# A change to a kernel

A Trainium2 kernel in Tile. Each change is traced through the code before it is run; then its result is given, and at the end why.

## The inputs

From the reference program:

~~~python
kernel_name = 'mk_hybrid_d1_jaxref_r4_9d0803'
~~~

The reference program's inputs, by name, type and shape:

~~~text
L0_attn_a_x: float32 [2, 2048, 256]
L0_attn_a_Wq: float32 [256, 256]
L0_attn_a_bq: float32 [256]
L0_attn_a_Wk: float32 [256, 64]
L0_attn_a_bk: float32 [64]
L0_attn_a_Wv: float32 [256, 64]
L0_attn_a_bv: float32 [64]
L0_attn_a_Wo: float32 [256, 256]
L0_attn_a_bo: float32 [256]
L0_attn_b_Wq: float32 [256, 256]
L0_attn_b_Wk: float32 [256, 256]
L0_attn_b_Wv: float32 [256, 256]
L0_attn_b_Wo: float32 [256, 256]
L0_attn_b_Wg1: float32 [256, 16]
L0_attn_b_Wg2: float32 [16, 256]
L0_attn_b_ln_w: float32 [256]
L0_attn_b_ln_b: float32 [256]
L0_ffn_cn_w1: float32 [256, 256]
L0_ffn_cn_b1: float32 [256]
L0_ffn_cn_w2: float32 [256, 128]
L0_ffn_cn_b2: float32 [128]
L0_ffn_cn_w3: float32 [128, 64]
L0_ffn_cn_b3: float32 [64]
L0_ffn_cn_w4: float32 [64, 1]
L0_ffn_cn_b4: float32 [1]
L0_ffn_gc_w1: float32 [256, 128]
L0_ffn_gc_b1: float32 [128]
L0_ffn_gc_w2: float32 [128, 64]
L0_ffn_gc_b2: float32 [64]
L0_ffn_gc_w3: float32 [64, 1]
L0_ffn_gc_b3: float32 [1]
L0_ffn_adaptive_range: float32 [1]
~~~

## The kernel

This version passes the check below. Parts that the changes do not touch are left out, as marked.

~~~python
from contextlib import ExitStack
import numpy as np
import concourse.bass as bass
import concourse.tile as tile
from concourse import mybir
from concourse._compat import with_exitstack
F32 = mybir.dt.float32
F32R = mybir.dt.float32r
AF = mybir.ActivationFunctionType
ALU = mybir.AluOpType
AX = mybir.AxisListType
PSUM = bass.MemoryType.PSUM
P = 128
B, N, D = 2, 2048, 256
T = B * N
BLK = 512
NB = T // BLK
BPB = N // BLK
KB = N // P
HD = 16
KV = 4
G = 4
EPS = 1e-5
def _columns(parts):
    at, off = {}, 0
    for name, width in parts:
        at[name] = (off, off + width)
        off += width
    return at, off
_CONST, _NCONST = _columns(
    [
        ("ident", P), ("mean", P), ("ones", P), ("rot", P), ("triu", P), ("diag", P), ("sel", KV),
        ("even", 1), ("odd", 1), ("sign", 1), ("mhalf", 4), ("cols", 2 * D), ("cos", N), ("sin", N),
    ]
)
_WA, _NWA = _columns(
    [
        ("wk", 2 * P), ("bk", 1), ("wv", 2 * P), ("bv", P), ("wq", 2 * G * P), ("bq", G),
        ("wo", G * D), ("bo", 2),
    ]
)
_WF, _NWF = _columns(
    [
        ("w1", 2 * D), ("w2", 2 * P), ("w3", 64), ("w4", P), ("b1", 2), ("b2", 1), ("b3", 1), ("b4", 1),
        ("g1", 2 * P), ("g2", 64), ("g3", P), ("gb1", 1), ("gb2", 1), ("gb3", 1), ("range", 1),
    ]
)
_WB, _NWB = _columns(
    [
        ("wq", 2 * D), ("wk", 2 * D), ("wv", 2 * D), ("wo", 2 * D), ("wg1", 2 * HD), ("wg2", D),
        ("lnw", 2), ("lnb", 2),
    ]
)
def _interleave(gens):
    gens = list(gens)
    while gens:
        gens = [g for g in gens if next(g, "end") != "end"]
def _staggered(gens):
    live, waiting = [], list(gens)
    while live or waiting:
        if waiting:
            live.append(waiting.pop(0))
        live = [g for g in live if next(g, "end") != "end"]
@with_exitstack
def tile_hybrid(ctx: ExitStack, tc: tile.TileContext, x: bass.AP, consts: bass.AP, wa_d: bass.AP, wf_d: bass.AP, wb_d: bass.AP, out: bass.AP):
    nc = tc.nc
    mm = nc.tensor.matmul
    keep = ctx.enter_context(tc.tile_pool(name="keep", bufs=1))
# ... lines 69 to 74 stand in the diff
        return t[:rows, at[name][0] : at[name][1]]
    ident, mean_w, ones = const("ident"), const("mean"), const("ones")
    sign = const("sign")
    def blk(t, j):
# ... lines 79 to 95 stand in the diff
            for t in range(4):
                nc.tensor.transpose(tr[:, t * P : (t + 1) * P], z[:, t, c * P : (c + 1) * P], ident)
            evacuate(c, tr)
# ... lines 99 to 105 stand in the diff
            pick = hold.tile([P, P], F32R, name="a_pick")
            wvb = hold.tile([P, _WA["wq"][0] - _WA["wv"][0]], F32, name="wvb")
            wk = hold.tile([P, 2, 64], F32, name="a_wk")
            wq = hold.tile([P, 2, D], F32, name="a_wq")
            wo = hold.tile([P, 2, D], F32, name="a_wo")
            bk = hold.tile([64, 1], F32, name="a_bk")
            bq = hold.tile([P, 2], F32, name="a_bq")
            bo = hold.tile([P, 2], F32, name="a_bo")
            bo_row = hold.tile([P, D], F32, name="a_bo_row")
            wv, bv = wvb[:, 0 : 2 * P].rearrange("p (c m) -> p c m", c=2), wvb[:, 2 * P :]
            sb = st.enter_context(tc.tile_pool(name="a_sb", bufs=2))
            dram = st.enter_context(tc.tile_pool(name="a_dram", bufs=2, space=bass.MemoryType.DRAM))
            pss = st.enter_context(tc.tile_pool(name="a_s", bufs=3, space=PSUM))
            psp = st.enter_context(tc.tile_pool(name="a_p", bufs=4, space=PSUM))
            pav = st.enter_context(tc.tile_pool(name="a_av", bufs=1, space=PSUM))
            def setup():
                wkb = sb.tile([P, 2 * P], F32, tag="pb", name="wkb", bufs=1)
                wqb = sb.tile([P, 2 * G * P], F32, tag="oc", name="wqb", bufs=1)
                for t, first in ((wkb, "wk"), (wqb, "wq"), (wvb, "wv")):
                    at = _WA[first][0]
                    nc.scalar.dma_start(t, wa_d[:, at : at + t.shape[1]])
                for to, of in ((wk, wkb), (wq, wqb)):
                    nc.vector.tensor_copy(
                        to.rearrange("p c (h x) -> p (c h) x", x=HD),
                        of.rearrange("p (h x) -> p h x", x=32)[:, :, 0:HD],
                    )
            def rows():
                dbq = wa_d[:, slice(*_WA["bq"])].rearrange("p (m e) -> p m e", e=2)
                dwo = wa_d[:, slice(*_WA["wo"])].rearrange("p (m e d) -> p m e d", e=2, d=D)
                heads = [(32 * r, e, 64 * e + 16 * r) for r in range(KV) for e in range(2)]
                for r in range(KV):
                    nc.gpsimd.dma_start(bk[16 * r : 16 * r + 16, :], wa_d[32 * r : 32 * r + 16, slice(*_WA["bk"])])
                for of, e, to in heads:
                    nc.gpsimd.dma_start(bq[to : to + 16, :], dbq[of : of + 16, :, e])
                yield
                for of, e, to in heads:
                    nc.sync.dma_start(wo[to : to + 16, :, :], dwo[of : of + 16, :, e, :])
                nc.sync.dma_start(bo, wa_d[:, slice(*_WA["bo"])])
                db = sb.tile([P, 2, P], F32, tag="pb", name="a_db", bufs=1)
                for c in range(2):
                    nc.vector.tensor_scalar(db[:, c, :], ident, bo[:, c : c + 1], None, ALU.mult)
                pb = psp.tile([P, BLK], F32, tag="p", name="a_pb")
                mm(pb[:, 0:D], ones, db.rearrange("p c f -> p (c f)"), start=True, stop=True)
                nc.vector.tensor_copy(bo_row, pb[:, 0:D])
                yield
            def spread(to, of, queues):
                n = 0
                for r in range(KV):
                    for c, half in enumerate(of):
                        at = 64 * (r % 2) + 16 * c
                        queues[n % len(queues)].dma_start(
                            to[r // 2][at : at + 16, :].bitcast(F32), half[16 * r : 16 * r + 16, :]
                        )
                        n += 1
            def arrive(j):
                b, t0 = j // BPB, (j % BPB) * BLK
                nc.sync.dma_start(tokens(j), x[b, t0 : t0 + BLK, :].rearrange("(t p) d -> p t d", p=P))
            def load(j, ld, more):
                next(more, None)
                z = ld.tile([P, 4, D], F32, tag="z", name=f"z{j}")
                normalize(z, lambda t: xs[:, 4 * j + t, :], ld, f"a{j}")
                yield
                zb = ld.tile([P, 2, BLK], F32, tag="zb", name=f"zb{j}")
                turn(
                    z, lambda c: psp.tile([P, BLK], F32, tag="p", name=f"tr{j}_{c}"),
                    lambda c, tr: nc.scalar.copy(zb[:, c, :], tr),
                )
                yield
                pk = psp.tile([P, BLK], F32, tag="p", name=f"pk{j}")
                for c in range(2):
                    mm(pk[0:64, :], wk[:, c, :], zb[:, c, :], start=(c == 0), stop=(c == 1))
                kf = ld.tile([64, BLK], F32, tag="kf", name=f"kf{j}", bufs=1)
                nc.scalar.activation(kf, pk[0:64, :], AF.Identity, bias=bk)
                kh = ld.tile([64, BLK], F32R, tag="kh", name=f"kh{j}", bufs=1)
                nc.vector.tensor_copy(kh, kf)
                nc.gpsimd.tensor_tensor(kf, kf, kh.bitcast(F32), ALU.subtract)
                spread(
                    [kP[p][:, j * BLK : (j + 1) * BLK] for p in range(2)], [kh.bitcast(F32)] * 2 + [kf] * 2,
                    [nc.sync, nc.gpsimd, nc.scalar] if j < BPB else [nc.sync],
                )
                yield
# ... lines 187 to 218 left out
            def largest():
                for u, (j, g) in enumerate(units):
# ... lines 221 to 223 left out
                    def step(kb, qi, r):
                        s = pss.tile([P, BLK], F32, tag="s", name=f"s{u}_{kb}_{qi}_{r}")
                        row = slice(64 * (r % 2), 64 * (r % 2) + 64)
# ... lines 227 to 257 left out
            def finish(u, av):
# ... lines 259 to 267 left out
                oc, sums = outs[j]
                ds, dr = (dram.tile([KV, BLK], F32, tag=t, name=f"{t}{u}") for t in ("ds", "dr"))
                nc.sync.dma_start(ds, avs[16:P:32, :])
                rs = sb.tile([P, 16], F32, tag="rs", name=f"rs{u}")
# ... lines 272 to 287 left out
                if g == G - 1:
                    for t in range(4):
                        po = psp.tile([P, BLK], F32, tag="p", name=f"po{j}_{t}")
# ... lines 291 to 299 left out
            def spaced(gens, every):
                live, waiting, n = [], list(gens), 0
                while live or waiting:
                    if waiting and n % every == 0:
                        live.append(waiting.pop(0))
                    live = [g for g in live if next(g, "end") != "end"]
# ... lines 306 to 317 left out
            for j in range(1, NB):
                arrive(j)
            steps = 0
            for n, _ in enumerate(spaced((load(j, ld, iter(())) for j in range(BPB)), 3)):
# ... lines 322 to 328 left out
            rest = spaced((load(j, ld, more) for j in range(BPB, NB)), 3)
# ... lines 330 to 337 left out
            av, last, done = None, None, iter(())
            def weigh(u, kb, es):
                for r in range(KV):
                    mm(
                        av[32 * r : 32 * r + 32, :], vA[:, units[u][0] // BPB * KB + kb, 32 * r : 32 * r + 32], es[r],
                        start=(kb == 0), stop=(kb == KB - 1),
                    )
            for u, kb in ((u, kb) for u in range(len(units)) for kb in range(KB)):
                qP, mrow = queries[u], mrows[u % 2]
                k0 = units[u][0] // BPB * N + kb * P
                t, es = [], []
                def score(r):
                    row = slice(64 * (r % 2), 64 * (r % 2) + 64)
                    t.append(psp.tile([P, BLK], F32, tag="p", name=f"p{u}_{kb}_{r}"))
                    mm(t[r], kP[r // 2][row, k0 : k0 + P], qP[r // 2][row, :], start=True, stop=False)
                def shift(r):
                    row = slice(64 * (r % 2), 64 * (r % 2) + 64)
                    mm(t[r], pick[row, :], mrow[r // 2][row, :], start=False, stop=True)
                def exp(r):
                    es.append(sb.tile([P, BLK], F32, tag="e", name=f"e{u}_{kb}_{r}", bufs=8))
                    nc.scalar.activation(es[r], t[r], AF.Exp, scale=1.0 / HD**0.5)
                ready = list(later)
                later.clear()
                next(ahead, None)
                next(ahead, None)
                score(0)
                score(1)
                shift(0)
                shift(1)
                exp(0)
                exp(1)
                if kb == 1:
                    next(done, None)
                score(2)
                next(ahead, None)
                score(3)
                shift(2)
                next(ahead, None)
                shift(3)
                exp(2)
                exp(3)
                for f in ready:
                    f()
                if last is not None:
                    if last[1] == 0:
                        av = pav.tile([P, BLK], F32, tag="av", name=f"av{last[0]}")
                    weigh(*last)
                    if last[1] == KB - 1:
                        done = finish(last[0], av)
                last = u, kb, es
                if kb > 1:
                    next(done, None)
                if kb == 4 and u + 2 < len(units):
                    project(u + 2)
                if kb % 2 == 0 and rest is not None and next(rest, "end") == "end":
                    rest = None
                    loads.close()
                    late = ctx.enter_context(tc.tile_pool(name="late", bufs=1, side="right"))
                    for n, (name, of) in enumerate((("wf", wf_d), ("wb", wb_d))):
                        weights[name] = late.tile([P, of.shape[1]], F32, name=name)
                        nc.sync.dma_start(weights[name], of)
                    for name in ("w4", "b3"):
                        at = slice(*_WF[name])
                        nc.sync.dma_start(weights["wf"][64:P, at], wf_d[0:64, at])
# ... lines 402 to 408 stand in the diff
        w3 = view(wf, _WF, "w3")
        w4, b3 = view(wf, _WF, "w4"), view(wf, _WF, "b3")
        b1, b2 = view(wf, _WF, "b1"), view(wf, _WF, "b2")
        g1 = view(wf, _WF, "g1").rearrange("p (c m) -> p c m", c=2)
        g2, g3 = view(wf, _WF, "g2"), view(wf, _WF, "g3", 64)
        with ExitStack() as st:
# ... lines 415 to 422 stand in the diff
            nc.vector.tensor_scalar(hb4, view(wf, _WF, "b4"), 0.5, None, ALU.mult)
            hgb3 = hold.tile([P, 1], F32, name=f"f{n}_hgb3")
            nc.vector.tensor_scalar(hgb3, view(wf, _WF, "gb3"), 0.5, None, ALU.mult)
            beta = hold.tile([P, 1], F32, name=f"f{n}_beta")
# ... lines 427 to 442 stand in the diff
                nc.vector.tensor_reduce(gm, part[:, :, b * BPB : (b + 1) * BPB], AX.X, ALU.add)
                nc.vector.tensor_scalar(gm, gm, 1.0 / N, None, ALU.mult)
                p1 = bank(f"p1{t}")
                for c in range(2):
                    mm(p1[:, 0:1], g1[:, c, :], gm[:, c : c + 1], start=(c == 0), stop=(c == 1))
                h1 = hold.tile([P, 1], F32, name=f"gh1{t}")
                nc.scalar.activation(h1, p1[:, 0:1], AF.Gelu, bias=view(wf, _WF, "gb1"))
                yield
                p2 = bank(f"p2{t}")
                mm(p2[0:64, 0:1], g2, h1, start=True, stop=True)
                h2 = hold.tile([64, 1], F32, name=f"gh2{t}")
                nc.scalar.activation(h2, p2[0:64, 0:1], AF.Gelu, bias=view(wf, _WF, "gb2", 64))
                yield
                p3 = bank(f"p3{t}")
                mm(p3[:, 0:1], g3, h2, start=True, stop=True)
                tg = hold.tile([P, 1], F32, name=f"tg{t}")
                nc.scalar.activation(tg, p3[:, 0:1], AF.Tanh, bias=hgb3, scale=0.5)
                alphas[b] = hold.tile([P, 1], F32, name=f"alpha{t}")
                nc.vector.tensor_scalar(alphas[b], tg, 0.7, view(wf, _WF, "range"), ALU.mult, ALU.mult)
                nc.vector.tensor_scalar(alphas[b], alphas[b], 0.1, sign, ALU.add, ALU.mult)
                yield
# ... lines 464 to 470 stand in the diff
                        q1 = bank(f"q1{t}_{e}_{m}")
                        for c in range(2):
                            mm(q1, w1[:, c, m * P : (m + 1) * P], zs[e][:, c, :], start=(c == 0), stop=(c == 1))
                        nc.scalar.activation(a1[e][:, m, :], q1, AF.Gelu, bias=b1[:, m : m + 1])
                yield
                a2 = [sb.tile([P, BLK], F32, tag="a2", name=f"a2{t}_{e}", bufs=4) for e in range(2)]
                for e in range(2):
                    q2 = bank(f"q2{t}_{e}")
                    for c in range(2):
                        mm(q2, w2[:, c, :], a1[e][:, c, :], start=(c == 0), stop=(c == 1))
                    nc.scalar.activation(a2[e], q2, AF.Gelu, bias=b2)
                yield
                q3 = bank(f"q3{t}")
                for e in range(2):
                    mm(q3[64 * e : 64 * e + 64, :], w3, a2[e], start=True, stop=True)
                a3 = sb.tile([P, BLK], F32, tag="a3", name=f"a3{t}", bufs=2)
                nc.scalar.activation(a3, q3, AF.Gelu, bias=b3)
                yield
                q4 = [bank(f"q4{t}_{e}") for e in range(2)]
                for e in range(2):
                    row = slice(64 * e, 64 * e + 64)
                    mm(q4[e], w4[row, :], a3[row, :], start=True, stop=True)
                for e in range(2):
                    tt = sb.tile([P, BLK], F32, tag="tt", name=f"tt{t}_{e}")
                    nc.scalar.activation(tt, q4[e], AF.Tanh, bias=hb4, scale=0.5)
                    cs = sb.tile([P, BLK], F32, tag="cs", name=f"cs{t}_{e}")
                    nc.vector.tensor_scalar(cs, tt, beta, alphas[js[e] // BPB], ALU.mult, ALU.add)
                    z = zs[e]
                    t0 = sb.tile([P, BLK], F32, tag="t0", name=f"t0{t}_{e}")
                    t1 = sb.tile([P, BLK], F32, tag="t1", name=f"t1{t}_{e}")
                    nc.vector.tensor_tensor(t0, cs, z[:, 1, :], ALU.mult)
                    nc.gpsimd.tensor_tensor(t1, cs, z[:, 0, :], ALU.mult)
                    nc.vector.tensor_tensor(z[:, 0, :], z[:, 0, :], t0, ALU.add)
                    nc.gpsimd.tensor_tensor(z[:, 1, :], z[:, 1, :], t1, ALU.subtract)
                yield
                if i < 2:
                    return
                for e in range(2):
                    j = js[e]
                    for h in range(2):
                        tr = bank(f"tr{t}_{e}_{h}")
                        for q in range(2):
                            at = slice((2 * h + q) * P, (2 * h + q + 1) * P)
                            for c in range(2):
                                nc.tensor.transpose(tr[:, q * D + c * P : q * D + (c + 1) * P], zs[e][:, c, at], ident)
                        half = tokens(j)[:, 2 * h : 2 * h + 2, :]
                        nc.vector.tensor_tensor(half, half, tr.rearrange("p (q d) -> p q d", q=2), ALU.add)
                    if store:
                        s0 = (j % BPB) * BLK
                        nc.sync.dma_start(
# ... lines 521 to 549 stand in the diff
                for m in range(2):
                    p = bank(f"p{name}_{m}")
# ... lines 552 to 621 stand in the diff
                        at = slice((2 * h + t) * P, (2 * h + t + 1) * P)
                        for c in range(2):
# ... lines 624 to 676 stand in the diff
                    for t in range(2):
# ... lines 678 to 710 stand in the diff
    a["ident"] = np.eye(P)
    a["mean"] = np.full((P, P), 1.0 / D)
    a["ones"] = np.ones((P, P))
    rot = np.zeros((P, P))
    for m in range(P):
        if m % HD < HD // 2:
            rot[m + HD // 2, m] = -1.0
        else:
            rot[m - HD // 2, m] = 1.0
    a["rot"] = rot
    a["triu"] = np.triu(np.ones((P, P)))
    a["diag"] = f[:, None] // HD == f[None, :] // HD
    a["sel"] = f[:, None] == 32 * np.arange(KV)[None, :] + HD
    a["even"] = ((f // HD) % 2 == 0)[:, None]
    a["odd"] = ((f // HD) % 2 == 1)[:, None]
    a["sign"] = np.where(f < 64, 1.0, -1.0)[:, None]
    a["mhalf"] = np.full((P, 4), -0.5)
    d = (np.arange(D) // HD) % 2
    a["cols"] = np.broadcast_to(np.concatenate([d == 0, d == 1])[None, :], (P, 2 * D))
    freq = np.float32(1.0) / np.float32(10000.0) ** (np.arange(0, HD, 2, dtype=np.float32) / np.float32(HD))
    ang = (np.arange(N, dtype=np.float32)[None, :] * freq[:, None]).astype(np.float64)
    a["cos"] = np.cos(ang)[f % (HD // 2)]
    a["sin"] = np.sin(ang)[f % (HD // 2)]
    return _pack(a, _CONST, _NCONST)
def _pack(arrays, at, width):
    got = np.zeros((P, width), np.float32)
    for name, (lo, hi) in at.items():
        a = arrays[name]
        got[: a.shape[0], lo:hi] = a
    return got
def _rows(w):
    return w.reshape(-1, P, w.shape[1]).transpose(1, 0, 2).reshape(P, -1)
def _column(b):
    return b.reshape(-1, P).T
def _spread(w):
    w = w.reshape(*w.shape[:-1], -1, HD)
    return np.concatenate([w, np.zeros_like(w)], axis=-1).reshape(*w.shape[:-2], -1)
def _heads(w):
    return w.reshape(*w.shape[:-1], KV, G, HD).swapaxes(-3, -2).reshape(w.shape)
def kernel(**inputs):
    import concourse.bacc as bacc
    from concourse.bass_utils import run_bass_kernel_spmd
    i = {k: np.asarray(v) for k, v in inputs.items()}
    a = {k[len("L0_attn_a_") :]: v for k, v in i.items() if k.startswith("L0_attn_a_")}
    b = {k[len("L0_attn_b_") :]: v for k, v in i.items() if k.startswith("L0_attn_b_")}
    f = {k[len("L0_ffn_") :]: v for k, v in i.items() if k.startswith("L0_ffn_")}
    def with_ones(v):
        v = _spread(v).copy()
        v[HD::32] = 1.0
# ... lines 760 to 762 left out
    wa = {
        "wk": _rows(_spread(a["Wk"])),
        "bk": with_ones(a["bk"])[:, None],
        "wv": _rows(_spread(a["Wv"])),
        "bv": everywhere(with_ones(a["bv"])),
        "wq": _rows(_spread(_heads(a["Wq"]))),
        "bq": _column(_spread(_heads(a["bq"]))),
        "wo": _rows(_spread(a["Wo"].T).T),
        "bo": _column(a["bo"]),
    }
    wf = {
# ... lines 774 to 776 left out
        "g1": _rows(f["gc_w1"]), "g2": f["gc_w2"], "g3": np.broadcast_to(f["gc_w3"], (64, P)),
# ... lines 778 to 780 left out
    wb = {
        "wq": _rows(b["Wq"]), "wk": _rows(b["Wk"]), "wv": _rows(b["Wv"]), "wo": _rows(b["Wo"]),
        "wg1": _rows(b["Wg1"]), "wg2": b["Wg2"], "lnw": _column(b["ln_w"]), "lnb": _column(b["ln_b"]),
    }
    arrays = {
# ... lines 786 to 789 left out
        "in_wb": _pack(wb, _WB, _NWB),
    }
    nc = bacc.Bacc("TRN2", target_bir_lowering=False, num_devices=1)
    args = [
        nc.dram_tensor(name, v.shape, mybir.dt.from_np(v.dtype), kind="ExternalInput").ap() for name, v in arrays.items()
    ]
    args.append(nc.dram_tensor("out", (B, N, D), F32, kind="ExternalOutput").ap())
# ... lines 797 to 800 left out
~~~

## The check

Each version is built for the chip and then run in the instruction-level simulator with its race detector on. The run must end, and the outputs must be finite and agree with the reference within bounds. A version can fail by a data race, a semaphore race, a deadlock, NaN or inf, wrong values, a read of memory that it has not written, or a refusal by the build. The simulator fills memory that was never written with NaN and refuses most reads of bytes that still belong to an earlier tile. Tile gives a tile its slot at its first write; tiles of one tag take their slots in the order in which the code first writes them, while other ready work may be reordered; a deadlock over slots is found when the kernel is built.

## Change 1, to the kernel above

~~~diff
--- before.py
+++ after.py
@@ -69,6 +69,7 @@
     small = keep.tile([P, _CONST["cos"][0]], F32, name="small")
     weights = {}
     xs = keep.tile([P, T // P, D], F32, name="xs")
+    zq = keep.tile([P, 2, T], F32, name="zq")
     def const(name):
         return small[:, _CONST[name][0] : _CONST[name][1]]
     def view(t, at, name, rows=P):
@@ -79,17 +80,26 @@
         return t[:, :, j * BLK : (j + 1) * BLK]
     def tokens(j):
         return xs[:, 4 * j : 4 * j + 4, :]
-    def normalize(z, of, sb, name):
+    def statistics(of, sb, name, eps=EPS):
         st = sb.tile([P, 4, 6], F32, tag="ln_st", name=f"st_{name}")
         mv = sb.tile([P, 4, 2], F32, tag="ln_mv", name=f"mv_{name}")
         for t in range(4):
             nc.vector.bn_stats(st[:, t, :], of(t))
             nc.vector.bn_aggr(mv[:, t, :], st[:, t, :])
         rs = sb.tile([P, 4], F32, tag="ln_rs", name=f"rs_{name}")
-        nc.vector.tensor_scalar(rs, mv[:, :, 1], EPS, None, ALU.add)
+        nc.vector.tensor_scalar(rs, mv[:, :, 1], eps, None, ALU.add)
         nc.gpsimd.tensor_tensor(rs, rs, const("mhalf"), ALU.pow)
+        return mv, rs
+    def normalize(z, of, sb, name, on_act=False):
+        mv, rs = statistics(of, sb, name)
+        if on_act:
+            nb = sb.tile([P, 4], F32, tag="ln_nb", name=f"nb_{name}")
+            nc.vector.scalar_tensor_tensor(nb, mv[:, :, 0], -1.0, rs, ALU.mult, ALU.mult)
         for t in range(4):
-            nc.vector.tensor_scalar(z[:, t, :], of(t), mv[:, t, 0:1], rs[:, t : t + 1], ALU.subtract, ALU.mult)
+            if on_act:
+                nc.scalar.activation(z[:, t, :], of(t), AF.Identity, bias=nb[:, t : t + 1], scale=rs[:, t : t + 1])
+            else:
+                nc.vector.tensor_scalar(z[:, t, :], of(t), mv[:, t, 0:1], rs[:, t : t + 1], ALU.subtract, ALU.mult)
     def turn(z, bank, evacuate):
         for c in range(2):
             tr = bank(c)
@@ -99,7 +109,7 @@
     def attention_a():
         with ExitStack() as st:
             hold = st.enter_context(tc.tile_pool(name="a_hold", bufs=1))
-            qT = hold.tile([P, 2, T], F32, name="a_qT")
+            qT = zq
             kP = [hold.tile([P, T], F32R, name=f"a_kP{p}") for p in range(2)]
             vA = hold.tile([P, T // P, P], F32, name="a_v")
             mrows = [[hold.tile([P, BLK], F32R, name=f"a_m{i}_{p}") for p in range(2)] for i in range(2)]
@@ -402,7 +412,18 @@
             weigh(*last)
             for _ in finish(last[0], av):
                 pass
-    def ffn(n, store):
+    def ffn_norm(n, j, sb, bank, part):
+        z = sb.tile([P, 4, D], F32, tag="zt", name=f"zt{n}_{j}", bufs=2)
+        normalize(z, lambda t: xs[:, 4 * j + t, :], sb, f"f{n}_{j}", on_act=True)
+        yield
+        turn(
+            z, lambda c: bank(f"ztr{n}_{j}_{c}"),
+            lambda c, tr: nc.scalar.activation(
+                zq[:, c, j * BLK : (j + 1) * BLK], tr, AF.Copy, accum_out=part[:, c, j : j + 1]
+            ),
+        )
+        yield
+    def ffn(n, part, store, extra):
         wf = weights["wf"]
         w1 = view(wf, _WF, "w1").rearrange("p (c m) -> p c m", c=2)
         w2 = view(wf, _WF, "w2").rearrange("p (c m) -> p c m", c=2)
@@ -415,8 +436,6 @@
             hold = st.enter_context(tc.tile_pool(name=f"f{n}_hold", bufs=1, reuse_waits="tile"))
             sb = st.enter_context(tc.tile_pool(name=f"f{n}_sb", bufs=3, reuse_waits="tile"))
             ps = st.enter_context(tc.tile_pool(name=f"f{n}_ps", bufs=8, space=PSUM, reuse_waits="tile"))
-            zT = hold.tile([P, 2, T], F32, name=f"f{n}_zT")
-            part = hold.tile([P, 2, NB], F32, name=f"f{n}_part")
             def bank(name):
                 return ps.tile([P, BLK], F32, tag="ps", name=name)
             hb4 = hold.tile([P, 1], F32, name=f"f{n}_hb4")
@@ -427,16 +446,7 @@
             nc.vector.tensor_scalar(beta, view(wf, _WF, "range"), 0.3, sign, ALU.mult, ALU.mult)
             alphas = {}
             def norm(j):
-                z = sb.tile([P, 4, D], F32, tag="zt", name=f"zt{n}_{j}", bufs=2)
-                normalize(z, lambda t: xs[:, 4 * j + t, :], sb, f"f{n}_{j}")
-                yield
-                turn(
-                    z, lambda c: bank(f"ztr{n}_{j}_{c}"),
-                    lambda c, tr: nc.scalar.activation(
-                        zT[:, c, j * BLK : (j + 1) * BLK], tr, AF.Copy, accum_out=part[:, c, j : j + 1]
-                    ),
-                )
-                yield
+                return ffn_norm(n, j, sb, bank, part)
             def context(b):
                 t = f"f{n}_{b}"
                 gm = hold.tile([P, 2], F32, name=f"gm{t}")
@@ -464,7 +474,7 @@
             def cycle(i, pair):
                 js = (2 * pair, 2 * pair + 1)
                 t = f"f{n}_{i}_{pair}"
-                zs = [blk(zT, j) for j in js]
+                zs = [blk(zq, j) for j in js]
                 a1 = [sb.tile([P, 2, BLK], F32, tag="a1", name=f"a1{t}_{e}", bufs=4) for e in range(2)]
                 for e in range(2):
                     for m in range(2):
@@ -521,29 +531,62 @@
                             out[j // BPB, s0 : s0 + BLK, :].rearrange("(t p) d -> p t d", p=P), tokens(j)
                         )
                     yield
-            work = [norm(j) for j in range(BPB)] + [context(0), cycle(0, 0), norm(4), norm(5), cycle(0, 1)]
-            work += [norm(6), norm(7), context(1), cycle(0, 2), cycle(0, 3)]
+            if n == 0:
+                work = [norm(j) for j in range(BPB)] + [context(0), cycle(0, 0), norm(4), norm(5), cycle(0, 1)]
+                work += [norm(6), norm(7), context(1), cycle(0, 2), cycle(0, 3)]
+            else:
+                work = [context(0), cycle(0, 0), context(1)] + [cycle(0, pair) for pair in range(1, NB // 2)]
+            work += [extra(bank)]
             _staggered(work + [cycle(i, pair) for i in (1, 2) for pair in range(NB // 2)])
-    def attention_b():
+    class LinearAttention:
+        pass
+    def linear_setup(la, hold):
+        wb = weights["wb"]
+        la.part = hold.tile([P, 2, NB], F32, name="b_part")
+        la.rope = hold.tile([P, 2, N], F32, name="rope")
+        nc.sync.dma_start(la.rope.rearrange("p a n -> p (a n)"), consts[:, _CONST["cos"][0] :])
+        la.wg1 = hold.tile([P, 2, 32], F32, name="b_wg1")
+        la.wg2 = hold.tile([P, D], F32, name="b_wg2")
+        la.wo = hold.tile([P, 2, D], F32, name="b_wo")
+        la.shift = hold.tile([P, D], F32, name="b_shift")
+        la.veo = [hold.tile([P, 2 * (D + HD)], F32, name=f"b_veo{i}") for i in range(3)]
+        for t in [la.wg1, la.wg2] + la.veo:
+            nc.gpsimd.memset(t, 0.0)
+        for g in range(4):
+            nc.sync.dma_start(la.wg2[32 * g : 32 * g + HD, :], wb_d[0:HD, slice(*_WB["wg2"])])
+        nc.gpsimd.tensor_copy(la.wg1[:, :, 0:HD], view(wb, _WB, "wg1").rearrange("p (c m) -> p c m", c=2))
+    def linear_weights(la, hold, bank):
+        wb = weights["wb"]
+        wo = view(wb, _WB, "wo").rearrange("p (c m) -> p c m", c=2)
+        lnw, lnb = view(wb, _WB, "lnw"), view(wb, _WB, "lnb")
+        sg = hold.tile([P, 1], F32, name="b_sg")
+        nc.vector.tensor_reduce(sg, const("rot"), AX.X, ALU.add, negate=True)
+        nc.vector.tensor_scalar(la.rope[:, 1, :], la.rope[:, 1, :], sg, None, ALU.mult)
+        lb = hold.tile([P, 2, P], F32, name="b_lb")
+        for c in range(2):
+            nc.vector.tensor_scalar(la.wo[:, c, :], wo[:, c, :], lnw[:, c : c + 1], None, ALU.mult)
+            nc.vector.tensor_scalar(lb[:, c, :], ones, lnb[:, c : c + 1], None, ALU.mult)
+        yield
+        pw = bank("b_pw")
+        for c in range(2):
+            mm(pw[:, 0:D], mean_w, la.wo[:, c, :], start=(c == 0), stop=(c == 1))
+        for c in range(2):
+            mm(pw[:, D : 2 * D], lb[:, c, :], wo[:, c, :], start=(c == 0), stop=(c == 1))
+        nc.vector.tensor_copy(la.shift, pw[:, D : 2 * D])
+        nc.vector.tensor_tensor(la.wo, la.wo, pw[:, 0:D].unsqueeze(1).to_broadcast([P, 2, D]), ALU.subtract)
+        yield
+    def attention_b(la):
         wb = weights["wb"]
         def weight(name):
             return view(wb, _WB, name).rearrange("p (c m) -> p c m", c=2)
-        wq, wk, wv, wo, wg1 = (weight(n) for n in ("wq", "wk", "wv", "wo", "wg1"))
-        wg2 = view(wb, _WB, "wg2", HD)
-        lnw, lnb = view(wb, _WB, "lnw"), view(wb, _WB, "lnb")
-        cols = const("cols").rearrange("p (e d) -> p e d", e=2)
+        wq, wk, wv = (weight(n) for n in ("wq", "wk", "wv"))
+        swap = [(i // HD) * HD + (i + HD // 2) % HD for i in range(32)]
         with ExitStack() as st:
-            hold = st.enter_context(tc.tile_pool(name="b_hold", bufs=1, reuse_waits="tile"))
             sb = st.enter_context(tc.tile_pool(name="b_sb", bufs=2, reuse_waits="tile"))
-            rope = hold.tile([P, 2, N], F32, name="rope")
-            nc.sync.dma_start(rope.rearrange("p a n -> p (a n)"), consts[:, _CONST["cos"][0] :])
-            cos, sin = rope[:, 0, :], rope[:, 1, :]
-            ps = st.enter_context(tc.tile_pool(name="b_ps", bufs=8, space=PSUM, reuse_waits="tile"))
-            states = []
-            for b in range(B):
-                s = sb.tile([P, 2, P], F32, tag=f"state{b}", name=f"state{b}_0")
-                nc.gpsimd.memset(s, 0.0)
-                states.append(s)
+            ps = st.enter_context(tc.tile_pool(name="b_ps", bufs=7, space=PSUM, reuse_waits="tile"))
+            ps_state = st.enter_context(tc.tile_pool(name="b_state", bufs=1, space=PSUM, reuse_waits="tile"))
+            sums = ps_state.tile([P, B, 2, P], F32, name="b_sums")
+            states = [None] * B
             def bank(name):
                 return ps.tile([P, BLK], F32, tag="ps", name=name)
             def project(w, z, name, evacuate):
@@ -552,70 +595,73 @@
                     for c in range(2):
                         mm(p, w[:, c, m * P : (m + 1) * P], z[:, c, :], start=(c == 0), stop=(c == 1))
                     evacuate(m, p)
-            def by_tokens(z, w, name, evacuate):
-                for h in range(2):
-                    p = bank(f"p{name}_{h}")
-                    for q in range(2):
-                        t = 2 * h + q
-                        for c in range(2):
-                            mm(
-                                p[:, q * D : (q + 1) * D], z[:, c, t * P : (t + 1) * P], w[:, c, :],
-                                start=(c == 0), stop=(c == 1),
-                            )
-                    evacuate(h, p.rearrange("p (q d) -> p q d", q=2))
+            def by_tokens(z, w, h, name):
+                p = bank(f"p{name}_{h}")
+                for q in range(2):
+                    t = 2 * h + q
+                    for c in range(2):
+                        mm(
+                            p[:, q * D : (q + 1) * D], z[:, c, t * P : (t + 1) * P], w[:, c, :],
+                            start=(c == 0), stop=(c == 1),
+                        )
+                return p
             def rotate(a, n0, name):
-                c, s = (t[:, n0 : n0 + BLK] for t in (cos, sin))
+                c, s = (la.rope[:, i, n0 : n0 + BLK].unsqueeze(1).to_broadcast([P, 2, BLK]) for i in range(2))
                 r = sb.tile([P, 2, BLK], F32, tag=f"rot{name[0]}", name=f"rot{name}")
-                nc.gpsimd.tensor_tensor(r, a, c.unsqueeze(1).to_broadcast([P, 2, BLK]), ALU.mult)
-                t = sb.tile([P, 2, BLK], F32, tag="rsin", name=f"rsin{name}")
-                for m in range(2):
-                    pr = bank(f"pr{name}_{m}")
-                    mm(pr, const("rot"), a[:, m, :], start=True, stop=True)
-                    nc.vector.tensor_tensor(t[:, m, :], pr, s, ALU.mult)
+                nc.gpsimd.tensor_tensor(r, a, c, ALU.mult)
+                t = sb.tile([P, 2, BLK], F32, tag="swap", name=f"swap{name}")
+                nc.vector.stream_shuffle(t, a, swap)
+                nc.gpsimd.tensor_tensor(t, t, s, ALU.mult)
                 nc.vector.tensor_tensor(r, r, t, ALU.add)
                 return r
-            def block(b, i):
-                j = b * BPB + i
+            def block(j):
+                b, i = j // BPB, j % BPB
                 n0 = i * BLK
                 zt = sb.tile([P, 4, D], F32, tag="zt", name=f"bzt{j}")
-                normalize(zt, lambda t: xs[:, 4 * j + t, :], sb, f"b{j}")
-                yield
-                z = sb.tile([P, 2, BLK], F32, tag="z", name=f"bz{j}")
+                normalize(zt, lambda t: xs[:, 4 * j + t, :], sb, f"b{j}", on_act=True)
+                nc.gpsimd.tensor_tensor(
+                    tokens(j), tokens(j), la.shift.unsqueeze(1).to_broadcast([P, 4, D]), ALU.add
+                )
+                yield
+                z = sb.tile([P, 2, BLK], F32, tag="z", name=f"bz{j}", bufs=1)
                 turn(zt, lambda c: bank(f"bztr{j}_{c}"), lambda c, tr: nc.scalar.copy(z[:, c, :], tr))
                 yield
-                qs = sb.tile([P, 2, BLK], F32, tag="qs", name=f"qs{j}")
+                qs = sb.tile([P, 2, BLK], F32, tag="qs", name=f"qs{j}", bufs=1)
                 project(wq, z, f"q{j}", lambda m, p: nc.scalar.activation(qs[:, m, :], p, AF.Silu))
-                yield
-                ks = sb.tile([P, 2, BLK], F32, tag="ks", name=f"ks{j}")
+                q = rotate(qs, n0, f"q{j}")
+                yield
+                ks = sb.tile([P, 2, BLK], F32, tag="ks", name=f"ks{j}", bufs=1)
                 project(wk, z, f"k{j}", lambda m, p: nc.scalar.activation(ks[:, m, :], p, AF.Silu))
+                k = rotate(ks, n0, f"k{j}")
                 yield
                 pg = bank(f"pg{j}")
-                for c in range(2):
-                    mm(pg[0:HD, :], wg1[:, c, :], z[:, c, :], start=(c == 0), stop=(c == 1))
-                g1 = sb.tile([HD, BLK], F32, tag="g1", name=f"g1{j}")
-                nc.vector.tensor_copy(g1, pg[0:HD, :])
+                for h in range(2):
+                    for c in range(2):
+                        at = 32 * (2 * h + c)
+                        mm(
+                            pg[at : at + 32, 0 : BLK // 2], la.wg1[:, c, :], z[:, c, h * BLK // 2 : (h + 1) * BLK // 2],
+                            start=True, stop=True,
+                        )
+                g1 = sb.tile([P, BLK // 2], F32, tag="g1", name=f"g1{j}", bufs=1)
+                nc.scalar.copy(g1, pg[:, 0 : BLK // 2])
                 v = sb.tile([P, 4, D], F32, tag="v", name=f"bv{j}")
-                by_tokens(z, wv, f"v{j}", lambda h, p: nc.scalar.copy(v[:, 2 * h : 2 * h + 2, :], p))
-                veo = sb.tile([P, 4, 2, D], F32, tag="veo", name=f"veo{j}")
-                nc.gpsimd.tensor_tensor(
-                    veo, v.unsqueeze(2).to_broadcast([P, 4, 2, D]), cols.unsqueeze(1).to_broadcast([P, 4, 2, D]), ALU.mult
-                )
-                yield
-                q = rotate(qs, n0, f"q{j}")
-                qeo = sb.tile([P, 2, 2, BLK], F32, tag="qeo", name=f"qeo{j}")
-                for e, name in enumerate(("even", "odd")):
-                    nc.scalar.activation(qeo[:, :, e, :], q, AF.Copy, scale=const(name))
-                yield
-                k = rotate(ks, n0, f"k{j}")
-                yield
-                gate = sb.tile([P, 2, BLK], F32, tag="ks", name=f"gate{j}")
+                def values(h):
+                    p = by_tokens(z, wv, h, f"v{j}")
+                    nc.scalar.copy(v[:, 2 * h : 2 * h + 2, :].rearrange("p t d -> p (t d)"), p)
+                values(0)
+                gate = sb.tile([P, 2, BLK], F32, tag="gate", name=f"gate{j}")
+                pgate = [bank(f"pgate{j}_{m}") for m in range(2)]
+                for m, h in ((0, 0), (1, 1), (1, 0), (0, 1)):
+                    row = slice(64 * h, 64 * h + 64)
+                    mm(
+                        pgate[m][:, h * BLK // 2 : (h + 1) * BLK // 2], la.wg2[row, m * P : (m + 1) * P], g1[row, :],
+                        start=True, stop=True,
+                    )
                 for m in range(2):
-                    pgate = bank(f"pgate{j}_{m}")
-                    mm(pgate, wg2[:, m * P : (m + 1) * P], g1, start=True, stop=True)
-                    nc.scalar.activation(gate[:, m, :], pgate, AF.Tanh, scale=0.5)
-                nc.vector.tensor_scalar(gate, gate, 0.5, 0.5, ALU.mult, ALU.add)
-                yield
-                kt = sb.tile([P, 4, D], F32, tag="kt", name=f"kt{j}")
+                    nc.scalar.activation(gate[:, m, :], pgate[m], AF.Tanh, scale=0.5)
+                yield
+                values(1)
+                kt = sb.tile([P, 4, D], F32, tag="kt", name=f"kt{j}", bufs=1)
                 for h in range(2):
                     pt = bank(f"pt{j}_{h}")
                     for t in range(2):
@@ -624,53 +670,80 @@
                             nc.tensor.transpose(pt[:, t * D + c * P : t * D + (c + 1) * P], k[:, c, at], ident)
                     nc.scalar.copy(kt[:, 2 * h : 2 * h + 2, :].rearrange("p t d -> p (t d)"), pt)
                 yield
-                og = sb.tile([P, 2, BLK], F32, tag="qs", name=f"og{j}")
-                for t in range(4):
+                og = sb.tile([P, 2, BLK], F32, tag="og", name=f"og{j}", bufs=1)
+                qeo, ens = {}, {}
+                def ready(t):
                     tok = slice(t * P, (t + 1) * P)
+                    qeo[t] = sb.tile([P, 2, 2, P], F32, tag="qeo", name=f"qeo{j}_{t}", bufs=3)
+                    for e, name in enumerate(("even", "odd")):
+                        nc.scalar.activation(qeo[t][:, :, e, :], q[:, :, tok], AF.Copy, scale=const(name))
+                    to = la.veo[(4 * j + t) % 3].rearrange("p (e y) -> p e y", e=2)[:, :, 0:D]
+                    nc.scalar.copy(
+                        to.rearrange("p e (h x) -> p e h x", x=32)[:, :, :, 0:HD],
+                        v[:, t, :].rearrange("p (h e x) -> p e h x", e=2, x=HD),
+                    )
+                def energies(t):
+                    tok = slice(t * P, (t + 1) * P)
+                    if t < 3:
+                        ready(t + 1)
                     pes = [bank(f"pe{j}_{t}_{w}") for w in range(4)]
                     for c in range(2):
                         for w in range(4):
                             row = slice(32 * w, 32 * w + 32)
                             mm(
-                                pes[w][:, 2 * c * P : (2 * c + 2) * P], k[row, c, tok], qeo[row, c, :, tok],
+                                pes[w][:, 2 * c * P : (2 * c + 2) * P], k[row, c, tok], qeo[t][row, c, :, :],
                                 start=True, stop=True,
                             )
-                    en = [sb.tile([P, 4, P], F32, tag="en", name=f"en{j}_{t}_{w}", bufs=8) for w in range(4)]
+                    ens[t] = [sb.tile([P, 4, P], F32, tag="en", name=f"en{j}_{t}_{w}", bufs=8) for w in range(4)]
                     for w in range(4):
                         nc.vector.tensor_tensor(
-                            en[w], pes[w].rearrange("p (h n) -> p h n", h=4),
+                            ens[t][w], pes[w].rearrange("p (h n) -> p h n", h=4),
                             const("triu").unsqueeze(1).to_broadcast([P, 4, P]), ALU.mult,
                         )
-                    state = states[b]
-                    if i < BPB - 1 or t < 3:
-                        pst = bank(f"pst{j}_{t}")
+                def output(t):
+                    tok = slice(t * P, (t + 1) * P)
+                    en, state = ens.pop(t), states[b]
+                    po = bank(f"bpo{j}_{t}")
+                    if state is not None:
                         for c in range(2):
-                            cs = slice(c * P, (c + 1) * P)
-                            mm(pst[:, cs], kt[:, t, cs], v[:, t, cs], start=True, stop=True)
-                        add = sb.tile([P, 2, P], F32, tag="add", name=f"add{j}_{t}")
-                        nc.vector.tensor_tensor(
-                            add, pst[:, 0 : 2 * P].rearrange("p (c m) -> p c m", c=2),
-                            const("diag").unsqueeze(1).to_broadcast([P, 2, P]), ALU.mult,
-                        )
-                        new = sb.tile([P, 2, P], F32, tag=f"state{b}", name=f"state{j}_{t}")
-                        nc.gpsimd.tensor_tensor(new, state, add, ALU.add)
-                        states[b] = new
-                    yield
-                    po = bank(f"bpo{j}_{t}")
+                            mm(
+                                po[:, c * P : (c + 1) * P], state[:, c, :], q[:, c, tok],
+                                start=True, stop=False, skip_group_check=True,
+                            )
                     for c in range(2):
-                        cs = slice(c * P, (c + 1) * P)
-                        mm(po[:, cs], state[:, c, :], q[:, c, tok], start=True, stop=False, skip_group_check=True)
                         for w in range(4):
                             d0 = c * P + 32 * w
                             for e in range(2):
                                 mm(
-                                    po[32 * w : 32 * w + 32, cs], veo[:, t, e, d0 : d0 + 32], en[w][:, 2 * c + e, :],
-                                    start=False, stop=(e == 1), skip_group_check=True,
+                                    po[32 * w : 32 * w + 32, c * P : (c + 1) * P],
+                                    la.veo[(4 * j + t) % 3][:, e * D + d0 : e * D + d0 + 32], en[w][:, 2 * c + e, :],
+                                    start=(state is None and e == 0), stop=(e == 1), skip_group_check=True,
                                 )
+                    nc.vector.scalar_tensor_tensor(
+                        og[:, :, tok], gate[:, :, tok], 1.0, po[:, 0 : 2 * P].rearrange("p (c m) -> p c m", c=2),
+                        ALU.add, ALU.mult,
+                    )
+                def learn(t):
+                    if i == BPB - 1 and t == 3:
+                        return
+                    for c in range(2):
+                        cs = slice(c * P, (c + 1) * P)
+                        mm(
+                            sums[:, b, c, :], kt[:, t, cs], v[:, t, cs],
+                            start=(i == 0 and t == 0), stop=True, skip_group_check=True,
+                        )
+                    states[b] = sb.tile([P, 2, P], F32, tag="state", name=f"state{j}_{t}", bufs=3)
                     nc.vector.tensor_tensor(
-                        og[:, :, tok], po[:, 0 : 2 * P].rearrange("p (c m) -> p c m", c=2), gate[:, :, tok], ALU.mult
-                    )
+                        states[b], sums[:, b, :, :], const("diag").unsqueeze(1).to_broadcast([P, 2, P]), ALU.mult
+                    )
+                ready(0)
+                yield
+                for t in range(4):
+                    energies(t)
                     yield
+                    output(t)
+                    learn(t)
+                pw = [by_tokens(og, la.wo, 0, f"w{j}")]
                 pog = []
                 for h in range(2):
                     pog.append(bank(f"pog{j}_{h}"))
@@ -678,33 +751,32 @@
                         at = slice((2 * h + t) * P, (2 * h + t + 1) * P)
                         for c in range(2):
                             nc.tensor.transpose(pog[h][:, t * D + c * P : t * D + (c + 1) * P], og[:, c, at], ident)
-                yt = sb.tile([P, 4, D], F32, tag="zt", name=f"byt{j}")
-                normalize(yt, lambda t: pog[t // 2][:, (t % 2) * D : (t % 2 + 1) * D], sb, f"bo{j}")
-                yield
-                y = sb.tile([P, 2, BLK], F32, tag="z", name=f"by{j}")
-                turn(
-                    yt, lambda c: bank(f"bytr{j}_{c}"),
-                    lambda c, tr: nc.scalar.activation(
-                        y[:, c, :], tr, AF.Identity, bias=lnb[:, c : c + 1], scale=lnw[:, c : c + 1]
-                    ),
+                _, rs = statistics(
+                    lambda t: pog[t // 2][:, (t % 2) * D : (t % 2 + 1) * D], sb, f"bo{j}", 4.0 * EPS
                 )
-                yield
-                def residual(h, p):
-                    half = tokens(j)[:, 2 * h : 2 * h + 2, :]
-                    nc.vector.tensor_tensor(half, half, p, ALU.add)
-                by_tokens(y, wo, f"w{j}", residual)
-                yield
-            work, n = [block(b, i) for i in range(BPB) for b in range(B)], 0
-            live = []
+                pw.append(by_tokens(og, la.wo, 1, f"w{j}"))
+                for t in range(4):
+                    nc.vector.scalar_tensor_tensor(
+                        xs[:, 4 * j + t, :], pw[t // 2][:, (t % 2) * D : (t % 2 + 1) * D], rs[:, t : t + 1],
+                        xs[:, 4 * j + t, :], ALU.mult, ALU.add,
+                    )
+                yield
+                yield from ffn_norm(1, j, sb, bank, la.part)
+            work, live, n = [block(j) for j in range(NB)], [], 0
             while live or work:
-                if work and n % 10 == 0:
+                if work and n % 5 == 0:
                     live.append(work.pop(0))
                 live = [g for g in live if next(g, "end") != "end"]
                 n += 1
     attention_a()
-    ffn(0, False)
-    attention_b()
-    ffn(1, True)
+    with ExitStack() as st:
+        hold = st.enter_context(tc.tile_pool(name="b_hold", bufs=1, reuse_waits="tile"))
+        la = LinearAttention()
+        part = hold.tile([P, 2, NB], F32, name="f_part")
+        linear_setup(la, hold)
+        ffn(0, part, False, lambda bank: linear_weights(la, hold, bank))
+        attention_b(la)
+        ffn(1, la.part, True, lambda bank: iter(()))
 def _constants():
     f = np.arange(P)
     a = {}
~~~

### Trace

**1. Hunks.**
- `zq` [128,2,4096] fp32 joins `keep`.
- `statistics` is split off; `normalize` gains a ScalarE path, tag `ln_nb`.
- `qT = zq`.
- `ffn_norm` writes `zq` and `part`; `zT` and `part` leave the ffn pool; `cycle` reads `zq`.
- `ffn(1)` drops its norms; `extra(bank)` joins the work list.
- `linear_setup` and `linear_weights` fill `rope`, `wg1`, `wg2`, `wo`, `shift`, three `veo`.
- `b_ps` has 7 banks, `sums` [128,2,2,128] takes the eighth.
- `rotate` uses `stream_shuffle`; `pg` and `pgate` are tiled; `z`, `qs`, `ks`, `g1`, `kt`, `og` get `bufs=1`.
- `ready`, `energies`, `output`, `learn` replace the chunk loop.
- The output norm is folded into `la.wo`; blocks start every 5 steps.
- `b_hold` spans both ffns and `attention_b`.

**2. SBUF during `attention_b`, bytes per partition, padded to 32.**
- `keep`: 5184 + 32768 + 32768 = 70720.
- `late`: 5696 + 9376 = 15072.
- `b_hold`: 64 + 64 + 16384 + 256 + 1024 + 2048 + 1024 + 6528 + 32 + 1024 = 28448.
- `b_sb` in KiB: zt 8, z 4, qs 4, ks 4, rotq 8, rotk 8, swap 8, g1 1, v 8, gate 8, kt 4, og 4, qeo 6, en 16, state 3 = 94 KiB = 96256, plus 384 of statistics.

The total is 210880. The Trainium skill, "SBUF — State Buffer", gives about 208 KiB (212992) usable, so roughly 2.1 KiB is spare. The ffn phase needs about 60 KiB in place of 94. PSUM is 7 + 1 = 8 banks.

**3. Slots.** Steps of one block: 1 normalize, 2 turn, 3 q, 4 k, 5 gate, 6 kt, 7 `ready(0)`, 8 `energies(0)`, 9–12 `output(t)`/`learn(t)`, 13–14 `ffn_norm`. Block j+1 runs five steps behind.
- `z`: read last at 6, rewritten at 7. `og`: 9–12, rewritten at 14.
- `rotq` 3–12, `v` and `gate` 5–12, two slots each: slot reused at 13 or 15.
- `kt`, one slot: block j+1 writes it at j's step 11, while `learn(3)` reads the old tile at 12. Is that a cycle? The `learn(3)` matmuls need `kt`, `v` and `sums` after the state read of step 11, and no `ps` slot. They can be moved ahead while `pt` holds two of seven banks, so the slot frees.

**4. First reads.**
- `veo` is memset, width 544. `e=0` lands at 32h..32h+15 and `e=1` at 272+32h = 256+32h+16. The read `e * D + d0` therefore finds zeros in the other head's half.
- Rotation for j=0: indices 0,1,2,0. `ready(3)` at step 10 follows `output(0)` at step 9. `ready(0)` of j=1 writes index 1 after `output(3)`.
- `pg`: `at` = 0, 32, 64, 96, so all 128 partitions × 256 columns are written before `g1` copies them.
- `la.part[:, c, j]` is written for j = 0..7 before `ffn(1)`.
- `sums[:, b]` is written on both `c` before the state read.
- The lines that use `qT` are left out.

No unwritten read appears in the printed lines.

**5. Arithmetic.**
- Row sums of `rot` are +1 on low rows and −1 on high rows; negated, low rows get −a[m+8]·sin, as the old matmul gave.
- `wg2` is repeated per 32 rows, so K=64 adds the two `c` halves.
- `(gate + 1) * po` doubles `og`; `4.0 * EPS` makes `rs` half as large, which cancels.
- The `mean_w` product gives column means of `la.wo`, whose subtraction supplies the centring. `pw`'s two groups run one after the other.

These agree with the old formulas.

**6. `pgate`.** `for m, h in ((0, 0), (1, 1), (1, 0), (0, 1))`, with `row = slice(64 * h, 64 * h + 64)`:
- #1: rows 0–63 → bank `pgate[0]`, columns 0–255.
- #2: rows 64–127 → bank `pgate[1]`, columns 256–511.
- #3: rows 0–63 → bank `pgate[1]`, columns 0–255.
- #4: rows 64–127 → bank `pgate[0]`, columns 256–511.

Each output spans 128 partitions, so all four quadrants are written. #2 and #3 are neighbours on TensorE, come from different row tiles, and write one bank. What orders #3 after the end of #2? Their inputs `la.wg2` and `g1` are ready for both at once, no other engine touches the tile in between, and Tile gives two TensorE instructions queue order only. Matmuls on different row groups start a few nanoseconds apart and overlap. The Trainium skill, "PSUM — Partial Sum Buffer", states that two TensorE writes from different row tiles of one tiling mode into one bank and quadrant collide, and that software must synchronise them. The old code had one K=16 matmul per bank. `pes[w]` still gives each row tile its own bank; `pgate` does not. Both banks receive both row tiles whatever order the four take. This is a PSUM bank conflict, first reached at block 0, step 5.

**7. `learn`.** `sums` is 512 fp32, one bank, with `start=(i == 0 and t == 0)` for both `c`. A starting matmul clears the written-bits of the whole bank on the quadrants it writes.
- t=0, c=0: clears, writes columns 0–127, sets their bits.
- t=0, c=1: clears again, including 0–127, and writes 128–255.
- t=1, c=0, `start=False`: bits clear, so it overwrites, and chunk 0's kᵀv is lost for features 0–127.
- j=4 repeats this at columns 256–383; batch 0's last `learn` (j=3, t=2) is over by then.

The states are finite and wrong from block 0, step 10.

**8. `output`.** With `state is None`, each `(c, w)` starts at `e == 0` and `e == 1` follows directly in the same quadrant, which is sound. With a state, both `c` matmuls carry `start=True` before any `veo` matmul. The second clears the bits of columns 0–127, so `c=0, e=0` with `start=False` overwrites the state term. Half of the features lose the contribution of earlier chunks in 31 of 32... corrected in the next step.

**9. Count.** There are 32 chunks; the first of each batch (j=0 and j=4, t=0) has no state, so 30 chunks are affected.

**10. Weighing.** Space fits narrowly and no slot cycle was found, so the build should go through. Steps 7 and 8 give wrong values on every schedule, but they show only when outputs are compared after the run. Step 6 has no ordering on any schedule and comes earlier, at block 0, step 5, while the race detector is running. The forecast is a PSUM bank conflict at `pgate[1]`; should the detector not report it, wrong values follow.

Verdict before the run: it fails with a data race (chance of passing: 2 in 100).

### Result

The version failed with a data race.

~~~text
PsumBankConflict: PSUM bank conflict (core 0): PE WRITE(pgate0_1_22329) and the earlier PE WRITE(pgate0_1_22329) both use PSUM bank 5, partitions 0-31, and nothing orders them: the earlier instruction is PE instruction #8919 and engine PE is only synchronized with PE instructions through #8913. PSUM collision: two Tensor Engine matmuls from different row tiles (stationary operands at SBUF partitions 64 and 0, tiling mode 64x128) write the same PSUM bank quadrant (partitions 0-127 and 0-127) without ordering. The PE array runs different row tiles of one tiling mode concurrently; on trn2 this is NRT error 1004 (PSUM_COLLISION) at 4 or more fp32 columns per matmul and silently wrong sums at 1-2 columns.
Prior Instruction I-22331 :  PE Matmult wait:S[DMAHW1_49]>=2256 out=[dt.float32@pgate0_1_22329_set+256:[[512, 128], [1, 256]]] in=[dt.float32@g10_22318_set+16384:[[256, 64], [1, 256]], dt.float32@b_wg2_21116_set+16512:[[256, 64], [1, 128]]] start_tensor_calc=True stop_tensor_calc=True tile_size=(64, 128) tile_position=(64, 0) 
Current Instruction I-22332 :  PE Matmult out=[dt.float32@pgate0_1_22329_set:[[512, 128], [1, 256]]] in=[dt.float32@g10_22318_set:[[256, 64], [1, 256]], dt.float32@b_wg2_21116_set+128:[[256, 64], [1, 128]]] start_tensor_calc=True stop_tensor_calc=True tile_size=(64, 128) tile_position=(0, 0)  update:S[PE_49]+=3
~~~

## Trying a fix

Step 6 found this: the message's stationary partitions 64 and 0 are its #2 and #3, both writing `pgate[1]`, in bank 5. Each bank must serve one `h`. Steps 7 and 8 also hold: the second `c` start clears the first's bits in `sums` and `po`, so both need mending.

~~~diff
--- before.py
+++ after.py
@@ -655,9 +655,12 @@
                     row = slice(64 * h, 64 * h + 64)
                     mm(
-                        pgate[m][:, h * BLK // 2 : (h + 1) * BLK // 2], la.wg2[row, m * P : (m + 1) * P], g1[row, :],
+                        pgate[h][:, m * BLK // 2 : (m + 1) * BLK // 2], la.wg2[row, m * P : (m + 1) * P], g1[row, :],
                         start=True, stop=True,
                     )
-                for m in range(2):
-                    nc.scalar.activation(gate[:, m, :], pgate[m], AF.Tanh, scale=0.5)
+                for h in range(2):
+                    nc.scalar.activation(
+                        gate[:, :, h * BLK // 2 : (h + 1) * BLK // 2],
+                        pgate[h].rearrange("p (m n) -> p m n", m=2), AF.Tanh, scale=0.5,
+                    )
                 yield
                 values(1)
@@ -705,11 +708,10 @@
                     en, state = ens.pop(t), states[b]
                     po = bank(f"bpo{j}_{t}")
-                    if state is not None:
-                        for c in range(2):
+                    for c in range(2):
+                        if state is not None:
                             mm(
                                 po[:, c * P : (c + 1) * P], state[:, c, :], q[:, c, tok],
                                 start=True, stop=False, skip_group_check=True,
                             )
-                    for c in range(2):
                         for w in range(4):
                             d0 = c * P + 32 * w
@@ -731,5 +733,5 @@
                         mm(
                             sums[:, b, c, :], kt[:, t, cs], v[:, t, cs],
-                            start=(i == 0 and t == 0), stop=True, skip_group_check=True,
+                            start=(i == 0 and t == 0 and c == 0), stop=True, skip_group_check=True,
                         )
                     states[b] = sb.tile([P, 2, P], F32, tag="state", name=f"state{j}_{t}", bufs=3)
~~~

Bank `pgate[h]` now sees only rows 64h to 64h+63, and the rearranged Tanh puts each half back. `po` finishes `c=0` before `c=1` starts. In `sums`, one start per batch clears the bank, so `c=1` overwrites and later chunks add. Slots, tile sizes and the 7 + 1 banks are unchanged. The risks are a refusal of the non-starting first write of `c=1` in `sums`, or a later race or value fault the first one hid; passing is likelier. Chance of passing: 77 in 100.

The patched version passed the check.

The run confirms that the patched version builds and meets the reference within bounds without a reported race; it was not run on a chip. The patch cures the fault and gives up no part of the change: neighbouring matmuls still alternate row tiles, now in separate banks. No run tested the `po` and `sums` hunks alone. "Each bank must serve one `h`" is too strong, since an ordering between the two writes would also do.

## Why change 1 failed

The deciding rule stands in the message and in the Trainium skill, "PSUM — Partial Sum Buffer", which agree: different row tiles of one tiling mode run concurrently and may not write one bank and quadrant unsynchronised, even in disjoint columns. At 256 columns a chip would raise error 1004. Before the change, one K=16 matmul filled each `pgate` bank, so no second row tile reached it.

The same page gives the rule for `po` and `sums`: a starting matmul clears the written-bits of its whole bank on the quadrants it writes, so a group still open there overwrites its partial sum. The old code finished `c=0` of `po` before `c=1` started, and added the states in SBUF. Within a `pgate` bank each matmul is a complete group, so the second start there harms nothing.

The trace in hindsight. Step 6 decided it. Step 8's "31 of 32" is false; the count is 30 of 32, as step 9 corrected. The sums of step 2 recount to 210880 bytes. The failing version was built and reached the simulator, which settles the narrow space and the `kt` slot question of step 3; the message settles step 10's doubt whether the detector would report the pair. The wrong values of steps 7 and 8 follow from the code and were not run alone. Step 4 noted that the `qT` lines were left out, and step 5 took for granted that `stream_shuffle` applies `swap` within each 32 partitions (`swap` is its own inverse, so its index direction cannot matter); the patched version keeps those lines, which clears them in the simulator only.

To carry over. When a matmul is split into row tiles by slicing the operands' partitions, list the bank that each row tile writes; two row tiles that write one bank and quadrant can collide even in disjoint columns unless the second write is made to wait for the end of the first, and queue order is no such wait.
